# Two attention layers, a quantised feed-forward and a top-4 mixture of experts

A Trainium2 kernel in raw Bass, and a series of changes to it. Each change is traced through the code, then its result is given.

The kernel gives each engine its own program in one `nc.Block`, and hand-placed semaphores are all that orders them. Attention runs over units `u`: PE writes scores into a PSUM bank, DVE's `mask_max` takes the masked maximum, ACT exponentiates, DVE and Pool normalise, and PE transposes the probabilities and mixes the values. Projections, layer norms and router products are "jobs" that share a few PSUM banks; `job_done` counts PE's results and `job_free` counts the evacuations. The router runs on DVE in numbered steps per batch, and batch 1's selection sits in `late_selection`, which passes `lg` and `ls` to two `Silu` activations on ACT whose quotient is minus the exponential, a sign that the division by the sum cancels. The expert loop then multiplies up, gates and multiplies down into `moe_bank`.

## The inputs

The reference program's inputs, by name, type and shape:

~~~text
x: float32 [2, 256, 128]
ctx_1024: float32 [2, 512, 128]
mask_1x1xSxS2_bk0: bool [1, 1, 256, 512]
mask_BxSxS2_bk1: bool [2, 256, 512]
g_xattn: float32 [2]
g_ffn: float32 [2]
L0_xattn_Wq: float32 [128, 128]
L0_xattn_bq: float32 [128]
L0_xattn_Wk: float32 [128, 128]
L0_xattn_bk: float32 [128]
L0_xattn_Wv: float32 [128, 128]
L0_xattn_bv: float32 [128]
L0_xattn_Wo: float32 [128, 128]
L0_xattn_bo: float32 [128]
L0_ffn_weight: float32 [128, 128]
L1_xattn_W_Q: float32 [1024, 128]
L1_xattn_b_Q: float32 [1024]
L1_xattn_W_K: float32 [1024, 128]
L1_xattn_b_K: float32 [1024]
L1_xattn_W_V: float32 [1024, 128]
L1_xattn_b_V: float32 [1024]
L1_xattn_W_out: float32 [128, 1024]
L1_xattn_b_out: float32 [128]
L1_ffn_Wg: float32 [128, 32]
L1_ffn_W1: float32 [32, 128, 64]
L1_ffn_W2: float32 [32, 64, 128]
L1_ffn_W3: float32 [32, 128, 64]
L1_ffn_Ws1: float32 [128, 128]
L1_ffn_Ws2: float32 [128, 128]
L1_ffn_Ws3: float32 [128, 128]
~~~

## The kernel

This version passes the check below. Parts that the changes do not touch are left out, as marked.

~~~python
import concourse.bass as bass
from concourse import mybir
from contextlib import ExitStack
F32 = mybir.dt.float32
F32R = mybir.dt.float32r
BF16 = mybir.dt.bfloat16
U8 = mybir.dt.uint8
ALU = mybir.AluOpType
ACT = mybir.ActivationFunctionType
X = mybir.AxisListType.X
P = 128
B, SQ, SK = 2, 256, 512
TOK = B * SQ
NT = TOK // P
NC = B * SK // P
NQ = SQ // P
NK = SK // P
LN_EPS = 1e-5
COL, NCOLS = {}, 0
for _name, _n in (("bq0", 1), ("bk0", 1), ("bq00", 1), ("bk00", 1), ("bq1", 8), ("bk1", 8), ("gates", 4), ("lo_k", 1), ("lo_q", 1),
                  ("neg_half", 4), ("bv0", 1), ("bv1", 8)):
    COL[_name], NCOLS = slice(NCOLS, NCOLS + _n), NCOLS + _n
FAR = 1.7e38
EXPERTS, HID, TOP = 32, 64, 4
CAP = 4 * TOK * TOP // EXPERTS
PAIRS = EXPERTS // 2
HALVES = PAIRS + 1
LEAD = 6
NS, NP, NCOL = 3, 6, 8
NV = 4
NV1 = 3
NKQ = 3
class Block:
    def __init__(self, m, layer, b, g, first):
        self.m, self.layer, self.b, self.g, self.first = m, layer, b, g, first
        self.heads, self.width, self.depth = ((4, 32, 8), (2, 64, 64))[layer]
# ... lines 37 to 44 left out
def make_blocks():
    blocks, first = [], 0
    for layer in range(2):
        for b in range(B):
            for g in range((4, 8)[layer]):
                blocks.append(Block(len(blocks), layer, b, g, first))
                first = blocks[-1].end
    return blocks
BLOCKS = make_blocks()
TOTAL = BLOCKS[-1].end
EXPERTS_AT = TOTAL - 1
QUADS = PAIRS // 2
STEPS = QUADS + 1
LN01_AT = 6
L1_AT = BLOCKS[8].first
Y_DONE = {(k.layer, k.b): k.out_at + 1 for k in BLOCKS if k.g == k.groups - 1}
LATE_JOBS = {"ln": 7, "logits": 8, "rank": 12, "turn_gate": 14}
LATE_ROUTER = {3: (0, 1), 5: (3,), 9: (6, 10), 12: (11,), 13: (12,)}
HIDDEN_AT = {e: (e,) for e in range(2 * STEPS)}
HIDDEN_AT.update({STEPS: (), STEPS + 1: (STEPS,), STEPS + 2: (STEPS + 1,), STEPS + 3: (STEPS + 2, STEPS + 3)})
JOB_BANKS = 4
TWO_BANKS_AT = 60
def make_plan():
    before = [("k", 0), ("kn", 0), ("ln", 0, 0), ("q", 0), ("qn", 0)]
    plan = {1: [("v0", 0)]}
    for k in BLOCKS[8:]:
        early = 1 if k.m == 10 else 0
        plan.setdefault(k.first - early - (14 if k.m == 9 else 13 if k.g or k.b else 15), []).append(("k", k.m))
        plan.setdefault(k.first - early - (12 if k.m < 10 else 11), []).append(("q", k.m))
    for n, name in enumerate(("kn", "qn", "v0")):
        plan.setdefault(LN01_AT + 7 + 2 * n, []).append((name, 1))
# ... lines 76 to 113 left out
BEFORE, PLAN, AFTER, NUMBER, PLACE, HIGHS = make_plan()
SECOND_BANK = next(j for j in PLACE if PLACE[j] == (1, 1))
MORE_ON_ACT = (36, 46, 48, 68, 70, 78, 80, 102, 110, 112)
GATE_SLOTS = 4
RING = 3
LAG = 3
WEIGHTS_AT = dict(zip((88, 90, 92, 94, 96, 98, 106, 107, 109, 110, 112, 113, 115, 116, 118, 119, 122, 123, 124, 125, 126, 127), range(22)))
WEIGHTS_LATER = {0: (22,), 1: (23, 24), 2: (25, 26)}
def on_act(u):
    return u % 2 == 1 or u in MORE_ON_ACT
SPLIT_AT = dict(zip((22, 32, 42, 49, 54, 58, 62, 66, 70, 74, 77, 80),
                    [("ctx", 0), ("ctx", 1)] + [("w1", g) for g in range(8)] + [("ctx", 2), ("ctx", 3)]))
EXPERT_PIECES = (slice(0, 6), slice(6, 12), slice(12, HALVES))
PIECES_FROM = 14
VALUES_AT = {4: (0, (0, 1, 2, 3)), 20: (1, (0,)), 22: (1, (1,)), 29: (1, (2,)), 37: (1, (3,))}
def mixes(k):
    return k.b + 1 if k.layer == 0 else k.m - 5
def turns_of_stack0(m):
    return m // 4 + (1 if m % 4 else 0)
def turns_of_stack(m):
    return (m - 8) // NKQ + 1
def turn_home(u):
    return u % 3 if u < L1_AT else u % 2
def score_home(u):
    return u % 3 if u < L1_AT else (u + 1) % 2
def maxed_before(u):
    return max((v + 1 for v in range(u) if score_home(v) == score_home(u)), default=0)
def copies_before(i, u):
    return (u - i + 2) // 3
def unit(u):
    k = [k for k in BLOCKS if k.first <= u < k.end][0]
    return (k, *divmod(u - k.first, NQ))
def build(nc, a, out):
    ctx = ExitStack()
    with ctx:
        def sb(name, shape, dt=F32):
            return ctx.enter_context(nc.sbuf_tensor(name, shape, dt))
        def sem(name):
            return ctx.enter_context(nc.semaphore(name))
        bank = [ctx.enter_context(nc.psum_tensor(f"bank{i}", [P, 512], F32)) for i in range(8)]
# ... lines 154 to 246 left out
        def w1_part(n, g):
            return (w1_early if g < 4 else w1_late)[:, g % 4, n, :, :]
        def w1_values(n, g):
            return (w1_early if g < 4 else w1_late)[:, g % 4:g % 4 + 2, n, 2, :]
# ... lines 251 to 262 left out
        def expert_step(low, which, d):
            if d < QUADS:
                return homes[3 * d + which][:, 256 * low:256 * low + 256]
            c = 256 * (which % 2) + 128 * low
            return homes[3 * d + which // 2][:, c:c + 128]
        def expert_part(low, which, p):
            d, i = divmod(p, 2)
            return expert_step(low, which, d)[:, i * P:(i + 1) * P]
# ... lines 271 to 333 left out
        BY_DVE, BY_POOL = ((0, 0), (3, 1)), ((0, 1), (2, 0), (2, 1), (3, 0))
        LN = {(0, 0): 0, (0, 1): 1, (1, 0): 2, (2, 0): 3, (1, 1): 4, (2, 1): 5, (3, 0): 6, (3, 1): 7}
        def ln_tiles(n, b):
            return range(NQ * b, NQ * b + NQ)
        def normed_rows(n, b):
            return (xn_ready, NQ * (BY_DVE.index((n, b)) + 1)) if (n, b) in BY_DVE else (xn_by_pool, NQ * (BY_POOL.index((n, b)) + 1))
        def gated(e):
            return e + 1 - (e + 1) // STEPS
        def jobs_done(groups):
            return 1 + max(n for j, n in NUMBER.items() if (j[0] in ("k", "q") and j[1] - 16 in groups)
                           or (j[0] == "v1" and 2 * j[1] - 8 in groups))
        def freed(job):
            return job_free[PLACE[job][0]], PLACE[job][1] + 1
        staged_k = nc.dram_tensor("staged_k", (B, P, 4, SK), F32R, kind="Internal").ap()
        staged_gate = nc.dram_tensor("staged_gate", (B, PAIRS, 2, SQ), F32, kind="Internal").ap()
        staged_q = nc.dram_tensor("staged_q", (B, P, 4, SQ), F32R, kind="Internal").ap()
        block = ctx.enter_context(nc.Block())
        @block.sync
        def _(sp):
# ... lines 353 to 362 left out
            def stage_k0(b):
                sp.wait_ge(*freed(("kn", b)))
                for low, src in ((0, k1_high[:, b, :]), (1, k1_low[:, b, :])):
                    sp.dma_start(staged_k[b, :, low::2, :].bitcast(F32),
                                 src.bitcast(F32).unsqueeze(1).to_broadcast([P, 2, SK])).then_inc(k_staged[b], 16)
            def stage_q0(b):
                sp.wait_ge(*freed(("qn", b)))
                for low in range(2):
                    sp.dma_start(staged_q[b, :, 2 * low:2 * low + 2, :].bitcast(F32),
                                 q1_split[:, b, low, :].bitcast(F32).unsqueeze(1).to_broadcast([P, 2, SQ])).then_inc(q_staged[b], 16)
            def stack_k0(k):
                i, c = k.m % 4, 32 * k.g
                sp.wait_ge(k_staged[k.b], 32)
                if k.m >= 4:
                    sp.wait_ge(scored, BLOCKS[k.m - 4].end)
                sp.dma_start(k0[:, i, :].bitcast(F32),
                             staged_k[k.b, c:c + 32, :, :].bitcast(F32).rearrange("c j k -> (c j) k")).then_inc(stacked0[i], 16)
# ... lines 380 to 405 left out
            def stack_k(k):
                i, s = k.m % 2, k.m % NKQ
                sp.wait_ge(*freed(("k", k.m)))
                sp.wait_ge(scored, BLOCKS[k.m - NKQ].end)
                for h in range(2):
                    sp.dma_start(k1_both[own[h], s, h, :].bitcast(F32), k1_low[own[h], i, :].bitcast(F32)).then_inc(k_stacked[s], 16)
                    sp.dma_start(k1_both[own[1 - h], s, h, :].bitcast(F32), k1_high[own[h], s, :].bitcast(F32)).then_inc(k_stacked[s], 16)
            def stack_q(k):
                i, s = k.m % 2, k.m % NKQ
                sp.wait_ge(*freed(("q", k.m)))
                sp.wait_ge(scored, BLOCKS[k.m - NKQ].end)
                for h in range(2):
# ... lines 418 to 441 left out
            def store(b):
                sp.wait_ge(y_used, 3 + b)
                sp.dma_start(out.rearrange("b (t p) d -> p b t d", p=P)[:, b, :, :],
                             x_sb[:, NQ * b:NQ * b + NQ, :]).then_inc(stored, 16)
            sp.wait_ge(job_done, jobs_done(range(8)))
            for b in range(B):
                sp.wait_ge(*freed(("turn_gate", b)))
                sp.dma_start(staged_gate[b].rearrange("p h t -> (p h) t"), gateT[b]).then_inc(gate_staged, 16)
                sp.wait_ge(gate_staged, 16 * (b + 1))
# ... lines 451 to 456 left out
        def _(pool):
            late = [0]
            def publish_late(ins):
                late[0] += 1
                ins.then_inc(late_ready, 1)
                pool.wait_ge(late_ready, late[0])
# ... lines 463 to 472 left out
            def norm(u):
                pool.wait_ge(recipped, u + 1)
                p = probs[:, u % NP, :]
                pool.tensor_scalar(p, p, rsum[:, u % NCOL:u % NCOL + 1], 1.0, ALU.mult, ALU.mult).then_inc(normed, 1)
            splits = [0]
            def split(high, low, full, ready):
                splits[0] += 1
                pool.tensor_scalar(high, full, 1.0, 1.0, ALU.mult, ALU.mult).then_inc(split_step, 1)
                pool.wait_ge(split_step, splits[0])
                pool.tensor_tensor(low, full, high.bitcast(F32), ALU.subtract).then_inc(ready, 1)
# ... lines 483 to 523 left out
            pool.wait_ge(ld["m0"], 16)
            pool.tensor_scalar(mask0[:, :, :], m0_u8[:, :, :], FAR, -FAR, ALU.mult, ALU.add).then_inc(mask_ready[0], 1)
            pool.wait_ge(fw_ready, 1)
            publish_late(pool.memset(val[:, 1:NV, :, :], 0.0))
            def values(b, g):
                if b:
                    pool.wait_ge(mixed, g + 1)
                pool.wait_ge(*freed(("v0", b)))
                cols_of = [x[:, :, :].rearrange("p k (h j c) -> p k h j c", h=4, j=4)[:, :, :, g, :] for x in (val[:, g, :, :], v_flat)]
                pool.tensor_scalar(cols_of[0], cols_of[1], 1.0, 1.0, ALU.mult, ALU.mult).then_inc(val_ready, 1)
            def scale_bias(layer):
                pool.wait_ge(tanh_ready, 1)
                pool.wait_ge(*((ld["bo1"], 32) if layer else (ld["bo0"], 16)))
                bo = (bo0, bo1)[layer]
                pool.tensor_scalar(bo[:, :], bo[:, :], tanh_g[:, layer:layer + 1], 1.0, ALU.mult, ALU.mult).then_inc(bias_scaled, 1)
            def add_bias(layer, b):
                pool.wait_ge(bias_scaled, layer + 1)
                pool.wait_ge(*normed_rows(2 * layer, b))
                x = x_sb[:, NQ * b:NQ * b + NQ, :]
                pool.tensor_tensor(x, x, (bo0, bo1)[layer][:, :].unsqueeze(1).to_broadcast([P, NQ, P]), ALU.add).then_inc(biased, 1)
            for t in range(-LEAD, TOTAL):
                if 0 <= t + LEAD - 3 < TOTAL:
# ... lines 546 to 572 left out
                if t >= 12 and t % 2 == 0 and t < 12 + 2 * B * NQ:
                    pool.wait_ge(ld["m1"], 16)
                    b, i = divmod((t - 12) // 2, NQ)
                    pool.tensor_scalar(mask1[:, b, i, :], m1_u8[:, b, i, :], -FAR, 0.0, ALU.mult,
                                       ALU.add).then_inc(mask_ready[1], 1)
                if t == TOTAL // 2 + 8:
                    pool.wait_ge(normed, t + LEAD - 2)
# ... lines 580 to 590 left out
        def _(act):
# ... lines 592 to 594 left out
            def exp(u):
                act.wait_ge(maxed, u + 1)
                if u >= NP:
                    act.wait_ge(turned, u - NP + 1)
# ... lines 599 to 621 left out
            def job(j):
# ... lines 623 to 657 left out
                    elif j[1] == 3:
                        act.activation(xnT[:, 0, c], job_bank[:, 0:SQ], ACT.Copy).then_inc(half_done, 1)
                        act.activation(x1_high[:, c], job_bank[:, 0:SQ], ACT.Copy).then_inc(x1_high_ready, 1)
                    else:
                        act.activation(xnT[:, j[1] % 3, c], job_bank[:, 0:SQ], ACT.Copy).then_inc(free, 1)
                elif name == "turn_x":
                    act.activation(xnT[:, 1, j[1] * SQ:(j[1] + 1) * SQ], job_bank[:, 0:SQ], ACT.Copy).then_inc(free, 1)
                elif name == "turn_fw":
                    act.activation(fwT[:, :], job_bank[:, 0:P], ACT.Copy).then_inc(free, 1)
                elif name == "turn_xq":
                    act.activation(xqT[:, :], job_bank[:, 0:SQ], ACT.Copy).then_inc(free, 1)
                elif name == "logits":
                    if j[1]:
                        act.wait_ge(sel_ready, 2)
                        for t in range(NQ):
                            logit = job_bank[:, t * EXPERTS:(t + 1) * EXPERTS]
                            act.activation(late_ex[:, t, :], logit, ACT.Silu, bias=lg[:, t:t + 1])
                            ins = act.activation(late_inv[:, t, :], logit, ACT.Silu, scale=-1.0, bias=ls[:, t:t + 1])
                        ins.then_inc(late_exped, 1)
                        return
                    act.wait_ge(lmax_ready, 1)
                    for t in range(NQ):
                        ins = act.activation(ex[:, t, :], job_bank[:, t * EXPERTS:(t + 1) * EXPERTS], ACT.Exp,
                                             bias=lg[:, t:t + 1], accum_out=ls[:, t:t + 1])
                        ins.then_inc(*((free, 1) if t == NQ - 1 else (half_done, 1)))
                elif name == "turn_gate":
                    act.activation(gateT[j[1]], job_bank[0:EXPERTS, 0:SQ], ACT.Copy).then_inc(free, 1)
            act.wait_ge(warm_ready, 1)
            act.activation(warm[:, :], warm[:, :], ACT.Exp)
            act.wait_ge(ld["cols"], 16)
            for j in BEFORE:
                job(j)
            act.activation(tanh_g[:, :], gates[:, :], ACT.Tanh).then_inc(tanh_ready, 1)
# ... lines 691 to 704 left out
            def high_hid(e):
                cols = 2 * SQ if e % STEPS < QUADS else SQ
                act.wait_ge(hid_ready, e + 1)
                if e >= RING:
                    act.wait_ge(down_done, e + 1 - RING)
                act.activation(hid_high[:, e % RING, 0:cols], hidT[:, e % RING, 0:cols], ACT.Copy).then_inc(high_hid_ready, 1)
            def copy_y(b):
                act.wait_ge(down_done, (b + 1) * STEPS)
                if b:
                    act.wait_ge(y_turned, b)
                act.activation(yT, moe_bank[b][:, 0:SQ], ACT.Copy).then_inc(yT_ready, 1)
            for b in range(B):
                for p in range(HALVES):
# ... lines 718 to 720 left out
                        attend(EXPERTS_AT + p + 1)
                    for j in AFTER.get(n - 1, ()):
                        if j not in (("ln", 3, 1), ("logits", 1)):
                            job(j)
                    if p % 2 == 0:
                        wide = 2 * SQ if p < PAIRS else SQ
                        act.wait_ge(u_ready, e + 1)
                        if e >= 2:
                            act.wait_ge(hid_ready, e - 1)
                        act.activation(silu[:, e % 2, 0:wide], u_bank[e % 2][:, 0:wide], ACT.Silu).then_inc(silu_ready, 1)
                        if n + 1 == LATE_JOBS["ln"]:
                            job(("ln", 3, 1))
                        if n == LATE_JOBS["logits"] + 2:
                            job(("logits", 1))
                        for done in HIDDEN_AT.get(e - 1, ()):
                            high_hid(done)
                    if n == HALVES + 7:
                        copy_y(0)
            high_hid(2 * STEPS - 1)
            copy_y(1)
        @block.vector
        def _(dve):
            steps = [0]
            def step(ins):
                steps[0] += 1
                ins.then_inc(dve_step, 1)
                dve.wait_ge(dve_step, steps[0])
            def steps_of(instructions):
                for ins in instructions:
                    steps[0] += 1
                    ins.then_inc(dve_step, 1)
                dve.wait_ge(dve_step, steps[0])
            def ln_stats(n, b):
                ts = ln_tiles(n, b)
                steps_of([dve.bn_stats(stats[:, t, :], x_sb[:, t, :]) for t in ts])
                steps_of([dve.bn_aggr(mv[:, t, :], stats[:, t, :]) for t in ts])
                cols = slice(ts[0], ts[-1] + 1)
                dve.tensor_scalar(veps[:, cols], mv[:, cols, 1], LN_EPS, None, ALU.add).then_inc(var_ready, 1)
            def ln_norm(n, b):
                dve.wait_ge(rstd_ready, LN[n, b] + 1)
                for t in ln_tiles(n, b):
                    dve.tensor_scalar(xn[:, t, :], x_sb[:, t, :], mv[:, t, 0:1], rstd[:, t:t + 1],
                                      ALU.subtract, ALU.mult).then_inc(xn_ready, 1)
            def add_y(layer, b, gate):
# ... lines 765 to 770 left out
                dve.scalar_tensor_tensor(out=x, in0=y, scalar=tanh_g[:, gate:gate + 1], in1=x,
                                         op0=ALU.mult, op1=ALU.add).then_inc(used, 1)
                dve.wait_ge(used, n)
            def mask_max(u):
# ... lines 775 to 780 left out
                dve.tensor_tensor_reduce(out=masked[:, u % NS, :], in0=score_bank[score_home(u)][:, :], in1=mask,
                                         scale=-float(k.depth) ** -0.5, scalar=3.0e38, op0=ALU.add, op1=ALU.min,
                                         accum_out=neg_max[:, c:c + 1]).then_inc(maxed, 1)
            def recip(u):
                c = u % NCOL
                dve.wait_ge(exped, u + 1)
                if u >= NCOL:
                    dve.wait_ge(normed, u - NCOL + 1)
                dve.reciprocal(rsum[:, c:c + 1], sums[:, c:c + 1]).then_inc(recipped, 1)
# ... lines 790 to 798 left out
            def job(j):
                name, n = j[0], NUMBER[j]
                job_bank, free = job_banks[PLACE[j][0]], job_free[PLACE[j][0]]
                if name == "v0":
                    dve.wait_ge(job_done, n + 1)
                    if j[1]:
                        dve.wait_ge(val_ready, 4)
                    dve.tensor_copy(v_flat, job_bank[:, :].rearrange("p (k c) -> p k c", k=NK)).then_inc(free, 1)
                elif name in ("kn", "qn"):
                    dve.wait_ge(high_ready, HIGHS[j])
                    if name == "kn":
                        low, bank_in, bias, high = k1_low[:, j[1], :], job_bank[:, :], bk0, k1_high[:, j[1], :]
                    else:
                        low, bank_in, bias, high = q1_split[:, j[1], 1, :], job_bank[:, 0:SQ], bq0, q1_split[:, j[1], 0, :]
                    dve.scalar_tensor_tensor(out=low, in0=bank_in, scalar=bias[:, 0:1], in1=high.bitcast(F32),
                                             op0=ALU.add, op1=ALU.subtract).then_inc(free, 1)
                elif name == "v1":
                    two, half = j[1:]
                    dve.wait_ge(job_done, n + 1)
                    if two >= 1:
                        dve.wait_ge(mixed, 8 if two < NV1 else 8 + 2 * (two - NV1 + 1))
                    dve.tensor_copy(val1[:, two % NV1, 2 * half:2 * half + 2, :],
                                    job_bank[:, :].rearrange("p (k c) -> p k c", k=2)).then_inc(free, 1)
                elif name == "ln" and j[1] >= 2:
                    dve.wait_ge(x1_high_ready, 2 * (j[1] - 2) + j[2] + 1)
                    c = slice(j[2] * SQ, (j[2] + 1) * SQ)
                    dve.tensor_tensor(x1_low[:, c], job_bank[:, 0:SQ], x1_high[:, c].bitcast(F32), ALU.subtract).then_inc(free, 1)
                elif name in ("k", "q"):
                    k = BLOCKS[j[1]]
                    i, row = k.m % 2, slice(k.g, k.g + 1)
                    if k.layer == 0:
                        dve.wait_ge(high_ready, HIGHS[j])
                        if name == "k":
                            dve.scalar_tensor_tensor(out=k0[:, 0, :], in0=job_bank[:, :], scalar=bk00[:, 0:1], in1=high_k.bitcast(F32),
                                                     op0=ALU.add, op1=ALU.add).then_inc(free, 1)
                            return
                        for h in range(2):
                            query0(h)
                        return
                    dve.wait_ge(high_ready, HIGHS[j])
                    if name == "k":
                        if k.m < 10:
                            dve.wait_ge(k_staged[k.m - 8], 32)
                        else:
                            dve.wait_ge(k_stacked[(k.m - 2) % NKQ], 64 * turns_of_stack(k.m - 2))
                        low, bank_in, bias, high = k1_low[:, i, :], job_bank[:, :], bk1, k1_high[:, k.m % NKQ, :]
                    else:
                        if k.m < 10:
                            dve.wait_ge(q_staged[k.m - 8], 32)
                        else:
                            dve.wait_ge(q_stacked[(k.m - 2) % NKQ], 64 * turns_of_stack(k.m - 2))
                        low, bank_in, bias, high = q1_split[:, i, 1, :], job_bank[:, 0:SQ], bq1, q1_split[:, i, 0, :]
                    dve.scalar_tensor_tensor(out=low, in0=bank_in, scalar=bias[:, row], in1=high.bitcast(F32),
                                             op0=ALU.add, op1=ALU.subtract).then_inc(free, 1)
            def query0(h):
                i, r = PLACE["q", 0][0], slice(32 * h, 32 * h + 32)
                ins = dve.scalar_tensor_tensor(out=q0[r, 0, h, :], in0=job_banks[i][r, 0:SQ], scalar=bq00[r, 0:1],
                                               in1=high_q[r, :].bitcast(F32), op0=ALU.add, op1=ALU.add)
                ins.then_inc(q0_ready if h < 3 else job_free[i], 1)
            def quantise(b, part):
# ... lines 859 to 874 left out
                else:
                    steps_of([dve.tensor_scalar(tmp[:, t, :], raw[:, t, :], qs[:, 2, t:t + 1], rounder, ALU.mult, ALU.add)
                              for t in range(NQ)])
                    dve.tensor_scalar(tmp[:, :, :], tmp[:, :, :], rounder + 7.0, -rounder, ALU.min, ALU.add).then_inc(job_free[i], 1)
                    dve.wait_ge(*freed(j))
                    for t in range(NQ):
                        dve.tensor_scalar(xq[:, t, :], tmp[:, t, :], -8.0, qs[:, 1, t:t + 1], ALU.max, ALU.mult).then_inc(xq_ready, 1)
# ... lines 882 to 894 left out
            def feed_forward(b, o):
# ... lines 896 to 903 left out
                if o == 10:
# ... lines 905 to 908 left out
                    x = x_sb[:, NQ * b:NQ * b + NQ, :]
                    dve.scalar_tensor_tensor(out=x, in0=job_bank[:, 0:SQ].rearrange("p (t c) -> p t c", c=P),
                                             scalar=tanh_g[:, 2:3], in1=x, op0=ALU.mult, op1=ALU.add).then_inc(free, 1)
                    dve.wait_ge(*freed(("ffn", b)))
                    ln_stats(2, b)
            def late_selection(o):
                logits = job_banks[PLACE["logits", 1][0]][:, 0:NQ * EXPERTS].rearrange("p (t e) -> p t e", e=EXPERTS)
                fourth = top8[:, :, TOP - 1:TOP].to_broadcast([P, NQ, EXPERTS])
                if o == 6:
                    dve.wait_ge(job_done, NUMBER["logits", 1] + 1)
                    steps_of([dve.max(late_top[:, t, :], logits[:, t, :]) for t in range(NQ)])
                    first = late_top[:, :, 0]
                    steps_of([dve.tensor_copy(top8[:, :, :], late_top),
                              dve.tensor_scalar(lg[:, :], first, -1.0, -1.0, ALU.mult, ALU.add),
                              dve.tensor_scalar(ls[:, :], first, 1.0, 1.0, ALU.mult, ALU.add)])
                    steps_of([dve.tensor_tensor(late_above, logits, fourth, ALU.is_gt),
                              dve.tensor_tensor(late_equal, logits, fourth, ALU.is_equal)])
                if o == 10:
                    step(dve.tensor_reduce(room[:, :], late_above, X, ALU.add))
                    dve.wait_ge(late_ready, 9)
                    steps_of([dve.tensor_tensor_scan(run[:, t, :], ones32[:, :], late_equal[:, t, :], room[:, t:t + 1],
                                                     ALU.mult, ALU.add) for t in range(NQ)])
                    step(dve.scalar_tensor_tensor(out=run[:, :, :], in0=run[:, :, :], scalar=float(TOP), in1=late_equal,
                                                  op0=ALU.is_le, op1=ALU.mult))
                    dve.tensor_tensor(sel_b[:, NQ:NT, :], run[:, :, :], late_above, ALU.add).then_inc(sel_ready, 1)
                if o == 11:
                    dve.wait_ge(late_exped, 1)
                    step(dve.reciprocal(sc[:, :, :], late_inv))
                    step(dve.tensor_tensor(late_ex, late_ex, sc[:, :, :], ALU.mult))
                    step(dve.tensor_reduce(late_sum, late_ex, X, ALU.add))
                    step(dve.reciprocal(lr[:, :], late_sum))
                    dve.tensor_tensor(late_sc, late_ex, lr[:, :].unsqueeze(2).to_broadcast([P, NQ, EXPERTS]),
                                      ALU.mult).then_inc(late_sc_ready, 1)
            def router(b, o):
                if o == 0:
                    dve.wait_ge(projected_out, 8 * b + 8)
                    add_y(1, b, 1)
                if o == 1:
                    ln_stats(3, b)
                if o == 3 and b:
                    ln_norm(3, b)
                if b:
                    late_selection(o)
                if o == 7 and not b:
                    dve.wait_ge(job_done, NUMBER["logits", b] + 1)
                    job_bank = job_banks[PLACE["logits", b][0]]
                    logits = job_bank[:, 0:NQ * EXPERTS].rearrange("p (t e) -> p t e", e=EXPERTS)
                    dve.tensor_reduce(lg[:, :], logits, X, ALU.max, negate=True).then_inc(lmax_ready, 1)
                if o == 8 and not b:
                    dve.wait_ge(late_ready, 9)
                    dve.wait_ge(*freed(("logits", b)))
                    step(dve.reciprocal(lr[:, :], ls[:, :]))
                    step(dve.tensor_tensor(sc[:, :, :], ex[:, :, :], lr[:, :].unsqueeze(2).to_broadcast([P, NQ, EXPERTS]), ALU.mult))
                    steps_of([dve.max(top8[:, t, :], sc[:, t, :]) for t in range(NQ)])
                fourth = top8[:, :, TOP - 1:TOP].to_broadcast([P, NQ, EXPERTS])
                if o == 9 and not b:
                    steps_of([dve.tensor_tensor(above[:, :, :], sc[:, :, :], fourth, ALU.is_gt),
                              dve.tensor_tensor(equal[:, :, :], sc[:, :, :], fourth, ALU.is_equal)])
                    step(dve.tensor_reduce(lg[:, :], above[:, :, :], X, ALU.add))
                    step(dve.tensor_scalar(room[:, :], lg[:, :], -1.0, float(TOP), ALU.mult, ALU.add))
                if o == 10 and not b:
# ... lines 970 to 973 left out
                    step(dve.tensor_tensor(sel[:, :, :], run[:, :, :], above[:, :, :], ALU.add))
                    dve.tensor_copy(sel_b[:, NQ * b:NQ * b + NQ, :], sel[:, :, :]).then_inc(sel_ready, 1)
                if o == (12 if b else 13):
                    j = ("rank", b)
# ... lines 978 to 981 left out
                    dve.scalar_tensor_tensor(out=kept[:, :, :], in0=rank, scalar=float(CAP),
                                             in1=sel_b[:, NQ:NT, :] if b else sel[:, :, :],
                                             op0=ALU.is_lt, op1=ALU.mult).then_inc(free, 1)
                    dve.wait_ge(*freed(("rank", b)))
                    if b:
                        dve.wait_ge(late_sc_ready, 1)
                        dve.tensor_tensor(wgt[:, :, :], late_sc, kept[:, :, :], ALU.mult).then_inc(wgt_ready, 1)
                    else:
                        dve.tensor_tensor(wgt[:, :, :], kept[:, :, :], sc[:, :, :], ALU.mult).then_inc(wgt_ready, 1)
            dve.wait_ge(ld["x0"], 16)
            ln_stats(0, 0)
            dve.wait_ge(ld["cols"], 16)
            for dst, bias, sign in ((minus_bk0, bk00, lo_k), (minus_bq0, bq00, lo_q)):
                dve.tensor_scalar(dst[:, :], bias[:, :], sign[:, 0:1], None, ALU.mult).then_inc(minus_ready, 1)
            ln_norm(0, 0)
            dve.wait_ge(late_ready, 2)
# ... lines 998 to 1025 left out
            def multiply(e):
                if e % STEPS == QUADS:
                    return
                v = v_bank[e % 3][:, :]
                dve.wait_ge(silu_ready, e + 1)
                dve.wait_ge(v_ready, e + 1)
                dve.tensor_tensor(v, v, silu[:, e % 2, :], ALU.mult).then_inc(prod_ready, 1)
# ... lines 1033 to 1072 left out
        def _(pe):
            def turn_tiles(dst, tiles, rows=P):
                for t, src in enumerate(tiles):
                    ins = pe.transpose(dst[0:rows, t * P:t * P + P], src, ident[:, :])
                return ins
            def three(dst, high, low, moving_high, moving_low):
                pe.matmul(dst, high, moving_high, start=True, stop=False)
                pe.matmul(dst, high, moving_low, start=False, stop=False)
                return pe.matmul(dst, low, moving_high, start=False, stop=True)
            def job(j):
                name, (i, before) = j[0], PLACE[j]
                job_bank = job_banks[i]
                if before:
                    pe.wait_ge(job_free[i], before)
                if j == SECOND_BANK:
                    pe.wait_ge(maxed, L1_AT - 1)
                if name in ("k", "q"):
                    k = BLOCKS[j[1]]
                    if k.layer == 1:
                        pe.wait_ge(w1_split, k.g + 1)
                        high, low = (w1_part(n, k.g)[:, 0 if name == "q" else 1, :] for n in range(2))
                        if name == "q":
                            pe.wait_ge(*freed(("ln", 2, k.b)))
                            c = slice(k.b * SQ, k.b * SQ + SQ)
                            ins = three(job_bank[:, 0:SQ], high, low, x1_high[:, c], x1_low[:, c])
                        else:
                            pe.wait_ge(ctx_split, 2 * k.b + 2)
                            c = slice(k.b * SK, k.b * SK + SK)
# ... lines 1101 to 1104 left out
                    if name == "q":
                        pe.wait_ge(*freed(("ln", 0, 0)))
                        ins = pe.matmul(job_bank[:, 0:SQ], w00T[:, 0, :], xnT[:, 0, 0:SQ], start=True, stop=True)
                    else:
# ... lines 1109 to 1114 left out
                elif name == "qn":
                    pe.wait_ge(*freed(("ln", 0, j[1])))
                    ins = pe.matmul(job_bank[:, 0:SQ], w0T[:, 0, :], xnT[:, 0, j[1] * SQ:j[1] * SQ + SQ], start=True, stop=True)
                elif name == "v0":
# ... lines 1119 to 1139 left out
                elif name == "turn_x":
                    pe.wait_ge(*freed(("out", j[1])))
                    ins = turn_tiles(job_bank, [x_sb[:, t, :] for t in ln_tiles(1, j[1])])
                elif name == "rotate":
                    pe.wait_ge(ld["had"], 16)
                    pe.wait_ge(*freed(("turn_x", j[1])))
                    b = j[1]
                    for t in range(NQ):
# ... lines 1148 to 1155 left out
                elif name == "ffn":
                    pe.wait_ge(*freed(("turn_fw",)))
                    pe.wait_ge(*freed(("turn_xq", j[1])))
                    for t in range(NQ):
                        ins = pe.matmul(job_bank[:, t * P:t * P + P], xqT[:, t * P:t * P + P], fwT[:, :], start=True, stop=True)
# ... lines 1161 to 1169 left out
                elif name == "rank":
                    pe.wait_ge(sel_ready, j[1] + 1)
                    for i in range(NQ):
                        t = j[1] * NQ + i
                        for s in range(t + 1):
                            ins = pe.matmul(job_bank[:, i * EXPERTS:(i + 1) * EXPERTS],
                                            (before_b if s == t else ones_b)[:, :], sel_b[:, s, :],
                                            start=(s == 0), stop=(s == t))
                else:
                    pe.wait_ge(wgt_ready, j[1] + 1)
                    ins = turn_tiles(job_bank, [wgt[:, t, :] for t in range(NQ)], rows=EXPERTS)
                ins.then_inc(job_done, 1)
            def scores(u):
                k, h, qt = unit(u)
                dst = score_bank[score_home(u)][:, :]
                i, q = k.m % 2, slice(qt * P, qt * P + P)
                if maxed_before(u):
                    pe.wait_ge(maxed, maxed_before(u))
                elif score_home(u) == 2:
                    pe.wait_ge(*freed(("kn", 0)))
                if k.layer == 0:
                    if k.m == 0:
                        pe.wait_ge(*freed(("k", 0)))
                        if h < 3:
                            pe.wait_ge(q0_ready, h + 1)
                        else:
                            pe.wait_ge(*freed(("q", 0)))
                    else:
                        pe.wait_ge(stacked0[k.m % 4], 80 * turns_of_stack0(k.m))
                    pe.matmul(dst, q0[:, k.m % 4, h, q], k0[:, k.m % 4, :], start=True, stop=True).then_inc(scored, 1)
                else:
                    pe.wait_ge(late_ready, 6)
                    s = k.m % NKQ
                    pe.wait_ge(k_stacked[s], 64 * turns_of_stack(k.m))
                    pe.wait_ge(q_stacked[s], 64 * turns_of_stack(k.m))
                    pe.matmul(dst, q1_high[:, s, h, q], k1_high[:, s, :], start=True, stop=False)
                    pe.matmul(dst, q1_both[:, s, h, q], k1_both[:, s, h, :], start=False, stop=True).then_inc(scored, 1)
            def turn(u):
                pe.wait_ge(normed, u + 1)
                i = turn_home(u)
                if u < L1_AT:
                    if u >= 3:
                        pe.wait_ge(copied0[i], u // 3)
                elif u < L1_AT + 2:
                    pe.wait_ge(copied0[i], copies_before(i, L1_AT))
                else:
                    pe.wait_ge(copied[i], (u - L1_AT) // 2)
                turn_tiles((turn_bank0 if u < L1_AT else turn_bank)[i], [probs[:, u % NP, n * P:n * P + P] for n in range(NK)]).then_inc(turned, 1)
            def mix(k):
                if k.layer:
                    for i in range(2):
                        pe.wait_ge(copied[i], (k.end - L1_AT) // 2)
                else:
                    for i in range(3):
# ... lines 1224 to 1228 left out
                else:
                    two, odd = divmod(k.m - 8, 2)
                    for half in range(2):
                        pe.wait_ge(*freed(("v1", two, half)))
                    v = val1[:, two % NV1, :, odd * P:odd * P + P]
                    first = last = True
# ... lines 1235 to 1242 left out
            def project_out(k):
                n = mixes(k)
                pe.wait_ge(mix_copied, n)
                if k.g == 0:
# ... lines 1247 to 1249 left out
                    else:
                        pe.wait_ge(copied0[2], copies_before(2, L1_AT))
                for t in range(NQ):
                    c = k.b * SQ + t * P
# ... lines 1254 to 1257 left out
            def keep_busy(n):
                for _ in range(n):
                    pe.matmul(mix_bank[:, 0:SQ], val[:, 0, 0, :], val[:, 0, 0:2, :], start=True, stop=True)
# ... lines 1261 to 1289 left out
                    pe.wait_ge(silu_ready, e - 1)
                if which == 1 and e >= 3:
                    pe.wait_ge(hid_ready, e - 2)
                for i, p in enumerate(range(2 * d, min(2 * d + 2, HALVES))):
                    ins = three(out[e % len(out)][:, i * SQ:(i + 1) * SQ], expert_part(0, which, p), expert_part(1, which, p),
                                x1_high[:, c], x1_low[:, c])
                ins.then_inc(ready, 1)
            def down(e):
                b, d = divmod(e, STEPS)
                if e == 0:
                    pe.wait_ge(mix_copied, mixes(BLOCKS[-1]))
                if d == 0 and b:
                    pe.wait_ge(wgt_ready, 2)
                if b == 0:
                    pe.wait_ge(weights_split, 3 * d + 3)
                pe.wait_ge(high_hid_ready, e + 1)
                pe.wait_ge(*((low_hid_ready, e + 1) if e < 2 * STEPS - 2 else (last_low_ready, e + 3 - 2 * STEPS)))
                y = moe_bank[b][:, 0:SQ]
                for i, p in enumerate(range(2 * d, min(2 * d + 2, HALVES))):
                    high, low = (hid[:, e % RING, i * SQ:(i + 1) * SQ] for hid in (hid_high, hid_low))
                    w_high, w_low = expert_part(0, 2, p), expert_part(1, 2, p)
                    pe.matmul(y, w_high, high, start=(p == 0), stop=False, skip_group_check=True)
                    pe.matmul(y, w_low, high, start=False, stop=False, skip_group_check=True)
                    ins = pe.matmul(y, w_high, low, start=False, stop=(p == PAIRS), skip_group_check=True)
                ins.then_inc(down_done, 1)
            def turn_y(b):
                pe.wait_ge(yT_ready, b + 1)
                if b:
                    pe.wait_ge(y_used, 3)
                turn_tiles(moe_bank[0], [tmp[:, t, :] for t in range(NQ)]).then_inc(y_turned, 1)
            for b in range(B):
                for p in range(HALVES):
# ... lines 1322 to 1324 left out
                    if n == 0:
                        pe.wait_ge(maxed, TOTAL)
                        pe.wait_ge(*freed(("ln", 3, 0)))
                    if n == 2:
                        pe.wait_ge(copied[0], (TOTAL - L1_AT) // 2)
                    if n == 3:
                        pe.wait_ge(copied[1], (TOTAL - L1_AT) // 2)
                    if p % 2 == 0:
                        up(e, 0, u_bank, u_ready)
# ... lines 1334 to 1339 left out
                    for j in AFTER.get(n, ()):
                        if j == ("ln", 3, 1):
                            pe.wait_ge(*freed(("logits", 0)))
                        job(j)
            for e in range(2 * STEPS - LAG, 2 * STEPS):
# ... lines 1345 to 1396 left out
def kernel(**inputs):
# ... lines 1398 to 1403 left out
    def give(name, array):
        arrays[f"in_{name}"] = array
        args[name] = nc.dram_tensor(f"in_{name}", array.shape, _mybir.dt.from_np(array.dtype), kind="ExternalInput").ap()
    for name, array in lay_out(inputs, _np).items():
        give(name, _np.ascontiguousarray(array))
    out = nc.dram_tensor("out_0", (2, 256, 128), _mybir.dt.float32, kind="ExternalOutput").ap()
# ... lines 1410 to 1413 left out
~~~

## The check

Each version is built for the chip and then run in the instruction-level simulator with its race detector on. The run must end, and the outputs must be finite and agree with the reference within bounds. A version can fail by a data race (a PSUM bank conflict among them), a semaphore race, a deadlock, NaN or inf, wrong values, a read of memory that it has not written, or a refusal by the build. The simulator fills memory that was never written with NaN and refuses most reads of bytes that still belong to an earlier tile.

## Change 1, to the kernel above

~~~diff
--- before.py
+++ after.py
@@ -1084,8 +1084,6 @@
                 job_bank = job_banks[i]
                 if before:
                     pe.wait_ge(job_free[i], before)
-                if j == SECOND_BANK:
-                    pe.wait_ge(maxed, L1_AT - 1)
                 if name in ("k", "q"):
                     k = BLOCKS[j[1]]
                     if k.layer == 1:
@@ -1181,12 +1179,10 @@
                 ins.then_inc(job_done, 1)
             def scores(u):
                 k, h, qt = unit(u)
-                dst = score_bank[score_home(u)][:, :]
+                dst = score_bank[u % 2][:, :]
                 i, q = k.m % 2, slice(qt * P, qt * P + P)
-                if maxed_before(u):
-                    pe.wait_ge(maxed, maxed_before(u))
-                elif score_home(u) == 2:
-                    pe.wait_ge(*freed(("kn", 0)))
+                if u >= 2:
+                    pe.wait_ge(maxed, u - 1)
                 if k.layer == 0:
                     if k.m == 0:
                         pe.wait_ge(*freed(("k", 0)))
@@ -1299,7 +1295,7 @@
                 if e == 0:
                     pe.wait_ge(mix_copied, mixes(BLOCKS[-1]))
                 if d == 0 and b:
-                    pe.wait_ge(wgt_ready, 2)
+                    pe.wait_ge(*freed(("logits", 1)))
                 if b == 0:
                     pe.wait_ge(weights_split, 3 * d + 3)
                 pe.wait_ge(high_hid_ready, e + 1)
~~~

The change makes `scores` alternate two banks, waiting on `maxed` at `u - 1`, drops the `SECOND_BANK` wait, and has `down` wait on `freed(("logits", 1))` instead of `wgt_ready`. Two things are to be checked: whether `scores(u)` writes the bank that `mask_max(u)` reads for every `u`, and whether `job_free` reaches that `freed` count, and only once `moe_bank[1]` may be overwritten.

`mask_max(u)` still reads `score_bank[score_home(u)]`, and `score_home(u)` is `u % 3` below `L1_AT`. `scores(u)` now writes `score_bank[u % 2]` and waits for `maxed` at `u - 1`. At `u = 4` it writes bank 0 after three maxima, those of units 0, 1 and 2. `mask_max(3)` reads `score_home(3) = 0`, the same bank, and is the fourth. The other waits, `freed(("k", 0))` and `q0_ready` at 3, count job evacuations, not score reads.

PE's write and DVE's read of one bank are thus unordered, which the Trainium skill's PSUM page calls a collision. The homes had already parted: `scores(2)` wrote `score_bank[0]` while `mask_max(2)` reads `score_bank[2]`. That gives wrong values, visible only in the outputs, whereas the conflict arises as unit 4 is scored.

In `down`, the new wait needs the free of `("logits", 1)`, but ACT's branch for that job increments `late_exped` and returns before the `free` line. This further fault lies at `d == 0` of batch 1, after all attention units, so the race on score bank 0 comes first.

Verdict: it fails with a data race.

Result: the version failed with a data race.

~~~text
PsumBankConflict: PSUM bank conflict (core 0): PE WRITE(bank0) and the earlier DVE READ(bank0) both use PSUM bank 0, partitions 0-31, and nothing orders them: the earlier instruction is DVE instruction #31 and engine PE is only synchronized with DVE instructions through #29. Two engines may not access one 2048-byte PSUM bank within the same 32-partition quadrant at the same time, reads included and whether or not their bytes overlap (here partitions 0-127 on DVE and 0-127 on PE): the bank is one single-ported RAM per partition and the hardware does not arbitrate. On trn2 the NEFF runs to completion and NRT reports TRAINIUM_NC_ERROR_TYPE_PSUM_COLLISION (NRT_EXEC_COMPLETED_WITH_ERR, code 1004), a colliding read can return corrupted data and a colliding Activation or DVE write is mostly dropped; measured for every pairing of a PE write, an Activation read or write and a DVE read or write in one block, clean across quadrants and across banks. Order the two with a semaphore wait, or put them on different banks. (neuron-cc's scheduler fences such pairs, in a pass concourse does not run; Tile serializes the accesses to each PSUM bank.)
[cut]
~~~

## Change 2, to the kernel above

~~~diff
--- before.py
+++ after.py
@@ -918,9 +918,10 @@
                     dve.wait_ge(job_done, NUMBER["logits", 1] + 1)
                     steps_of([dve.max(late_top[:, t, :], logits[:, t, :]) for t in range(NQ)])
                     first = late_top[:, :, 0]
-                    steps_of([dve.tensor_copy(top8[:, :, :], late_top),
-                              dve.tensor_scalar(lg[:, :], first, -1.0, -1.0, ALU.mult, ALU.add),
-                              dve.tensor_scalar(ls[:, :], first, 1.0, 1.0, ALU.mult, ALU.add)])
+                    copied_top = dve.tensor_copy(top8[:, :, :], late_top)
+                    dve.tensor_scalar(lg[:, :], first, -1.0, -1.0, ALU.mult, ALU.add).then_inc(lmax_ready, 1)
+                    dve.tensor_scalar(ls[:, :], first, 1.0, 1.0, ALU.mult, ALU.add).then_inc(lmax_ready, 1)
+                    step(copied_top)
                     steps_of([dve.tensor_tensor(late_above, logits, fourth, ALU.is_gt),
                               dve.tensor_tensor(late_equal, logits, fourth, ALU.is_equal)])
                 if o == 10:
~~~

The change has the `lg` and `ls` writes in `late_selection(6)` increment `lmax_ready` instead of `dve_step`, so DVE's wait there covers only the `top8` copy. Two things are to be checked: whether ACT's wait for `sel_ready` at 2 still orders both writes before its `Silu` reads, and whether `step(copied_top)` makes `top8` complete before `fourth` is read.

ACT's `("logits", 1)` job waits for `sel_ready` at 2, whose second increment is on the final add of `late_selection(10)`. Between the `ls` write and that add DVE runs two compares, a reduce, `NQ = 2` scans and the `is_le` instruction, with a `dve_step` wait after each group. The Trainium skill's VectorE page says that one intervening DVE instruction already removes a stale read, by DVE itself, of the previous one's result; here six stand between in DVE's in-order queue, and DVE has waited for all six before it issues the add. `lg` and `ls` have landed when ACT reads them as biases. The count of 3 on `lmax_ready` disturbs nobody: ACT's one wait on it is for at least 1, in `("logits", 0)`.

`step(copied_top)` adds 1 to `steps[0]`, attaches the `dve_step` increment to the `top8` copy and waits. Attaching it after later instructions were issued is what `steps_of` does too, since its list is issued before its loop. The preceding `steps_of` over `dve.max` had drained the count, and `lg` and `ls` no longer add to `dve_step`, so only the copy can supply the awaited value. `fourth` is read from a finished `top8`, and later `dve_step` counts stay exact.

Verdict: it passes the check.

Result: the version passed the check.

## Change 3, on top of change 2

~~~diff
--- before.py
+++ after.py
@@ -59,7 +59,7 @@
 L1_AT = BLOCKS[8].first
 Y_DONE = {(k.layer, k.b): k.out_at + 1 for k in BLOCKS if k.g == k.groups - 1}
 LATE_JOBS = {"ln": 7, "logits": 8, "rank": 12, "turn_gate": 14}
-LATE_ROUTER = {3: (0, 1), 5: (3,), 9: (6, 10), 12: (11,), 13: (12,)}
+LATE_ROUTER = {3: (0, 1), 5: (3,), 9: (6, 10), 10: (11,), 13: (12,)}
 HIDDEN_AT = {e: (e,) for e in range(2 * STEPS)}
 HIDDEN_AT.update({STEPS: (), STEPS + 1: (STEPS,), STEPS + 2: (STEPS + 1,), STEPS + 3: (STEPS + 2, STEPS + 3)})
 JOB_BANKS = 4
@@ -675,7 +675,6 @@
                             ins = act.activation(late_inv[:, t, :], logit, ACT.Silu, scale=-1.0, bias=ls[:, t:t + 1])
                         ins.then_inc(late_exped, 1)
                         return
-                    act.wait_ge(lmax_ready, 1)
                     for t in range(NQ):
                         ins = act.activation(ex[:, t, :], job_bank[:, t * EXPERTS:(t + 1) * EXPERTS], ACT.Exp,
                                              bias=lg[:, t:t + 1], accum_out=ls[:, t:t + 1])
@@ -730,7 +729,7 @@
                         act.activation(silu[:, e % 2, 0:wide], u_bank[e % 2][:, 0:wide], ACT.Silu).then_inc(silu_ready, 1)
                         if n + 1 == LATE_JOBS["ln"]:
                             job(("ln", 3, 1))
-                        if n == LATE_JOBS["logits"] + 2:
+                        if n == LATE_JOBS["logits"]:
                             job(("logits", 1))
                         for done in HIDDEN_AT.get(e - 1, ()):
                             high_hid(done)
~~~

The change drops ACT's `lmax_ready` wait before the `Exp` activations, moves its `("logits", 1)` job to `n == LATE_JOBS["logits"]`, and moves `late_selection(11)` to entry 10 of `LATE_ROUTER`. Two things are to be checked: whether the `lg` maximum for `("logits", 0)` is ordered before `Exp` reads it, and whether DVE can raise `sel_ready` to 2 while ACT waits at the earlier place.

For batch 0, `lg` gets its maximum from the `tensor_reduce` in `router(0, 7)`, which starts after `dve.wait_ge(job_done, NUMBER["logits", b] + 1)` and signals `lmax_ready`. ACT's `("logits", 0)` job uses `bias=lg[:, t:t + 1]` in `Exp`. The deleted wait was the line that tied the two. The other printed writes of `lg` come later: the one at `o == 9` follows `dve.wait_ge(*freed(("logits", b)))` at `o == 8`, and `late_selection(6)` follows PE's wait for `freed(("logits", 0))` before `("ln", 3, 1)`.

So `Exp` starts on the logits while DVE has still to reduce the 64 columns and store the result, and its bias operand is `lg` before the first write: a read of unwritten memory. The same missing wait also leaves `Exp` and the reduce unordered on the logits bank.

The second place lies behind this. `sel_ready` reaches 2 in `late_selection(10)`, whose `late_selection(6)` needs PE's `("logits", 1)`, and PE's `("ln", 3, 1)` waits for the batch-0 `Exp` to free its bank. The unwritten `lg` is therefore read before ACT meets its moved job.

Verdict: it reads memory that it has not written, or goes out of bounds.

Result: the version read memory that it had not written, or went out of bounds.

~~~text
RuntimeError: Attempt to read data for sbuf tensor lg (id: 52) accessed memory that's uninitialized
~~~
